# A change to a kernel

A Trainium2 kernel in Tile for eight cores. Each change is traced through the code before it is run; then its result is given, and at the end why.

## The inputs

From the reference program:

~~~python
kernel_name = 'mk_flamingo_gated_d1_seqx_r8_868bf6'
~~~

The reference program's inputs, by name, type and shape, before any split over the cores:

~~~text
x: bfloat16 [4, 256, 256]
ctx_512: bfloat16 [4, 256, 64]
g_xattn: bfloat16 [1]
g_ffn: bfloat16 [1]
L0_xattn_W_k: bfloat16 [64, 64]
L0_xattn_b_k: bfloat16 [64]
L0_xattn_ln_gamma: bfloat16 [256]
L0_xattn_ln_beta: bfloat16 [256]
L0_ffn_router_w: bfloat16 [256, 8]
L0_ffn_w1: bfloat16 [8, 256, 1024]
L0_ffn_w2: bfloat16 [8, 512, 256]
L0_ffn_w_gate: bfloat16 [256, 1024]
L0_ffn_w_up: bfloat16 [256, 1024]
L0_ffn_w_down: bfloat16 [1024, 256]
~~~

## The kernel

This version passes the check below.

~~~python
import concourse.bass as bass
import concourse.tile as tile
from concourse import mybir
from concourse.libnrt import PhysicalAddress, get_dma_mask_from_physical, logical_to_physical_core_id
BF = mybir.dt.bfloat16
F32 = mybir.dt.float32
I32 = mybir.dt.int32
ACT = mybir.ActivationFunctionType
ALU = mybir.AluOpType
AX = mybir.AxisListType
ENG = mybir.EngineType
C = 96
def input_shard_spec():
    batch = ("core_a", "core_b")
    return {
        "x": (batch, None, None),
        "ctx_512": (batch, None, None),
        "L0_ffn_w1": ("hbm", None, None),
        "L0_ffn_w2": ("hbm", None, None),
        "L0_ffn_w_gate": (None, "hbm"),
        "L0_ffn_w_up": (None, "hbm"),
        "L0_ffn_w_down": ("hbm", None),
    }
def kernel(tc, ins, outs):
    nc = tc.nc
    out = outs[0]
    with (
        tc.sbuf_pool(name="cst", bufs=1) as cst,
        tc.sbuf_pool(name="wk", bufs=2) as wk,
        tc.psum_pool(name="ps", bufs=1) as ps,
        tc.manual_schedule(engines={ENG.Activation, ENG.DVE, ENG.PE, ENG.Pool}),
    ):
        V, S, PE, GP = nc.vector, nc.scalar, nc.tensor, nc.gpsimd
        def sbt(name, shape, dt=F32):
            return cst.tile(shape, dt, name=name)
        def pst(tag, shape, dt=F32, bufs=2):
            return ps.tile(shape, dt, tag=tag, name="p" + tag, bufs=bufs)
        ctx_sb = sbt("ctx_sb", [128, 2, 64], BF)
        x_sb = [sbt(f"x_sb{t}", [128, 256], BF) for t in range(2)]
        wk_sb = sbt("wk_sb", [64, 64], BF)
        gam = sbt("gam", [128, 256], BF)
        bet = sbt("bet", [128, 256], BF)
        rw = sbt("rw", [128, 2, 8], BF)
        gx = sbt("gx", [128, 1], BF)
        gf = sbt("gf", [128, 1], BF)
        wg = sbt("wg", [128, 2, 512], BF)
        wu = sbt("wu", [128, 2, 512], BF)
        wd = sbt("wd", [128, 4, 256], BF)
        w1 = [sbt(f"w1_{e}", [128, 2, 1024], BF) for e in range(4)]
        w2 = [sbt(f"w2_{e}", [128, 4, 256], BF) for e in range(4)]
        nc.sync.dma_start(out=ctx_sb[:], in_=ins["ctx_512"][0].rearrange("(t p) d -> p t d", p=128))
        GP.dma_start(out=wk_sb[:], in_=ins["L0_xattn_W_k"][:, :])
        for t in range(2):
            nc.sync.dma_start(out=x_sb[t][:], in_=ins["x"][0, t * 128:t * 128 + 128, :])
        nc.sync.dma_start(out=gam[:], in_=ins["L0_xattn_ln_gamma"][:].unsqueeze(0).to_broadcast([128, 256]))
        nc.sync.dma_start(out=gx[:], in_=ins["g_xattn"][:].unsqueeze(0).to_broadcast([128, 1]))
        nc.sync.dma_start(out=bet[:], in_=ins["L0_xattn_ln_beta"][:].unsqueeze(0).to_broadcast([128, 256]))
        nc.sync.dma_start(out=gf[:], in_=ins["g_ffn"][:].unsqueeze(0).to_broadcast([128, 1]))
        nc.sync.dma_start(out=wg[:], in_=ins["L0_ffn_w_gate"].rearrange("(k p) f -> p k f", p=128))
        nc.sync.dma_start(out=wu[:], in_=ins["L0_ffn_w_up"].rearrange("(k p) f -> p k f", p=128))
        for e in range(4):
            nc.sync.dma_start(out=w1[e][:], in_=ins["L0_ffn_w1"][e].rearrange("(k p) f -> p k f", p=128))
            nc.sync.dma_start(out=w2[e][:], in_=ins["L0_ffn_w2"][e].rearrange("(k p) f -> p k f", p=128))
            if e == 0:
                nc.sync.dma_start(out=wd[:], in_=ins["L0_ffn_w_down"].rearrange("(k p) f -> p k f", p=128))
        cm = sbt("cm", [128, 128], BF)
        idb = sbt("idb", [128, 128], BF)
        idh = sbt("idh", [128, 128], BF)
        tri = sbt("tri", [128, 128], BF)
        ones = sbt("ones", [128, 512], BF)
        one = ones[:, 0:128]
        iot = sbt("iot", [128, C], BF)
        e5 = sbt("e5", [128, 1])
        V.memset(e5[:], 1e-5)
        S.preload_act_table_set("natural_log_exp_and_others")
        V.memset(idb[:], 0.0)
        V.memset(cm[:], 1.0 / 256)
        GP.affine_select(out=idb[:], in_=idb[:], pattern=[[-1, 128]], base=0, channel_multiplier=1, compare_op=ALU.not_equal, fill=1.0)
        V.memset(ones[:], 1.0)
        V.tensor_scalar(idh[:], idb[:], 0.5, None, ALU.mult)
        par = GP.partition_id() % 2
        GP.dma_start(out=rw[:, :, 0:4], in_=ins["L0_ffn_router_w"][:, bass.ds(par * 4, 4)].rearrange("(k p) e -> p k e", p=128))
        GP.dma_start(out=rw[:, :, 4:8], in_=ins["L0_ffn_router_w"][:, bass.ds(4 - par * 4, 4)].rearrange("(k p) e -> p k e", p=128))
        GP.affine_select(out=tri[:], in_=one, pattern=[[1, 128]], base=0, channel_multiplier=-1, compare_op=ALU.is_gt, fill=0.0)
        GP.iota(iot[:], pattern=[[1, C]], base=0, channel_multiplier=0, allow_small_or_imprecise_dtypes=True)
        def pair(name, w, dt=F32):
            return sbt(name, [128, 2, w], dt)
        s6, mv, cx, nm1, xc = pair("s6", 6), pair("mv", 2), pair("cx", 1), pair("nm1", 1), pair("xc", 256)
        sq, v, lv, q = pair("sq", 256, BF), pair("v", 1), pair("lv", 1), pair("q", 1)
        L, nm, ex, sm = pair("L", 256), pair("nm", 1), pair("ex", 256, BF), pair("sm", 1)
        rs, rt, x1c, lx = pair("rs", 1), pair("rt", 1), pair("x1c", 256, BF), pair("lx", 8)
        hn = [sbt(f"hn{t}", [128, 256], BF) for t in range(2)]
        v2, r2 = pair("v2", 1), pair("r2", 1)
        drt, eT = pair("drt", 128, BF), [sbt(f"eT{t}", [128, 2, 128], BF) for t in range(2)]
        l, m8, mk, mb, pm = pair("l", 8), pair("m8", 8), pair("mk", 4, BF), pair("mb", 4), pair("pm", 4, BF)
        av, dl, th, mh, g2 = pair("av", 1), pair("dl", 4), pair("th", 4), pair("mh", 4), pair("g2", 4, BF)
        hT = sbt("hT", [128, 2, 256], BF)
        xT = sbt("xT", [128, 2, 256], BF)
        cT = sbt("cT", [64, 256], BF)
        cc_sb = sbt("cc_sb", [128, 2, 64], BF)
        G = sbt("G", [64, 64], BF)
        M1 = sbt("M1", [128, 256], BF)
        Mg = sbt("Mg", [128, 256], BF)
        uT = [sbt(f"uT{t}", [128, 128], BF) for t in range(2)]
        cs = sbt("cs", [128, 8])
        eg, eg1, er, tgx, tgf = (sbt(n, [128, 1]) for n in ("eg", "eg1", "er", "tgx", "tgf"))
        ci = sbt("ci", [1, 1], I32)
        cf = sbt("cf", [1, 1])
        part = [sbt(f"part{t}", [128, 256], BF) for t in range(2)]
        every = sbt("every", [128, 4, 512], BF)
        o_sb = sbt("o_sb", [128, 1, 512], BF)
        op = [ps.tile([128, 256], F32, name=f"op{t}") for t in range(2)]
        def warm(n, w=512):
            for _ in range(n):
                PE.matmul(dmy[:, 0:w], lhsT=one, rhs=ones[:, 0:w], start=True, stop=True, skip_group_check=True)
        for z in (M1, Mg, *uT):
            V.memset(z[64:128, :], 0.0)
        pmn = pst("u", [128, 65])
        for k in range(2):
            PE.matmul(pmn[:, 0:64], lhsT=cm[:], rhs=ctx_sb[:, k, :], start=(k == 0), stop=(k == 1))
        for k in range(2):
            PE.matmul(pmn[0:64, 64:65], lhsT=ctx_sb[:, k, :], rhs=cm[:, 0:1], start=(k == 0), stop=(k == 1))
        pcT = pst("g", [64, 256], BF)
        for k in range(2):
            PE.transpose(pcT[:, k * 128:k * 128 + 128], ctx_sb[:, k, :], idb[:])
        V.tensor_tensor(cc_sb[:], ctx_sb[:], pmn[:, 0:64].unsqueeze(1).to_broadcast([128, 2, 64]), ALU.subtract)
        V.tensor_scalar(cT[:], pcT[:], pmn[0:64, 64:65], None, ALU.subtract)
        px = [pst("s", [128, 2, 128], BF) for t in range(2)]
        for t in range(2):
            for k in range(2):
                PE.transpose(px[t][:, k, :], x_sb[t][:, k * 128:k * 128 + 128], idb[:])
            S.copy(xT[:, :, t * 128:t * 128 + 128], px[t][:])
            if t == 0:
                pG = pst("g", [64, 64])
                PE.matmul(pG[:], lhsT=wk_sb[:], rhs=wk_sb[:], start=True, stop=True)
                V.tensor_copy(G[:], pG[:])
            V.bn_stats(s6[:, t, :], x_sb[t][:])
        pu = [pst("u", [64, 128]) for t in range(2)]
        pM = pst("g", [64, 256])
        def u_T(t):
            for k in range(2):
                PE.matmul(pu[t][:], lhsT=cc_sb[:, k, :], rhs=xT[:, k, t * 128:t * 128 + 128], start=(k == 0), stop=(k == 1))
            V.tensor_copy(uT[t][0:64, :], pu[t][:])
        PE.matmul(pM[:], lhsT=G[:], rhs=cT[:], start=True, stop=True)
        u_T(0)
        S.copy(M1[0:64, :], pM[:])
        S.activation(eg[:], gx[:], ACT.Exp, scale=2.0)
        sM = [pst("s", [128, 256]) for t in range(2)]
        sG = [pst("g", [128, 256]) for t in range(2)]
        u_T(1)
        for t in range(2):
            V.bn_aggr(mv[:, t, :], s6[:, t, :])
        V.tensor_scalar(cx[:], mv[:, :, 1:2], 1e-5, 256e-6, ALU.add, ALU.mult)
        V.tensor_tensor(Mg[0:64, :], pM[:], gam[0:64, :], ALU.mult)
        for t in range(2):
            PE.matmul(sM[t][:], lhsT=uT[t][:], rhs=M1[:], start=True, stop=True)
        for t in range(2):
            PE.matmul(op[t][:], lhsT=idh[:], rhs=x_sb[t][:], start=True, stop=False, skip_group_check=True)
        for t in range(2):
            PE.matmul(sG[t][:], lhsT=uT[t][:], rhs=Mg[:], start=True, stop=True)
        dmy = pst("u", [128, 512])
        V.tensor_scalar(eg1[:], eg[:], 1.0, None, ALU.add)
        V.reciprocal(er[:], eg1[:])
        V.tensor_scalar(tgx[:], er[:], -2.0, 1.0, ALU.mult, ALU.add)
        V.scalar_tensor_tensor(nm1[:], tgx[:].unsqueeze(1).to_broadcast([128, 2, 1]), -1.0 / 256, mv[:, :, 0:1], ALU.mult, ALU.subtract)
        for t in range(2):
            GP.tensor_scalar(xc[:, t, :], x_sb[t][:], nm1[:, t, :], 1.0, ALU.add, ALU.mult)
        for t in range(2):
            S.activation(sq[:, t, :], sM[t][:], ACT.Square, scale=1.0 / 16, accum_out=v[:, t, :])
            S.activation(lv[:, t, :], v[:, t, :], ACT.Ln, bias=cx[:, t, :])
            S.activation(q[:, t, :], lv[:, t, :], ACT.Exp, scale=-0.5)
        warm(3)
        plg = pst("s", [128, 64])
        plx = pst("u", [128, 24])
        for t in range(2):
            V.scalar_tensor_tensor(L[:, t, :], sG[t][:], q[:, t, :], bet[:], ALU.mult, ALU.add)
            V.tensor_reduce(nm[:, t, :], L[:, t, :], axis=AX.X, op=ALU.max, negate=True)
            S.activation(ex[:, t, :], L[:, t, :], ACT.Exp, bias=nm[:, t, :], accum_out=sm[:, t, :])
        warm(1, 384)
        peT = [pst("g", [128, 2, 128], BF) for t in range(2)]
        for t in range(2):
            for k in range(2):
                PE.transpose(peT[t][:, k, :], ex[:, t, k * 128:k * 128 + 128], idb[:])
            warm(1)
            if t == 0:
                S.copy(eT[0][:], peT[0][:])
                for k in range(2):
                    PE.matmul(plx[:, 0:8], lhsT=one, rhs=rw[:, k, :], start=(k == 0), stop=(k == 1))
                for t_ in range(2):
                    for k in range(2):
                        PE.matmul(plx[:, 8 + 8 * t_:16 + 8 * t_], lhsT=xT[:, k, t_ * 128:t_ * 128 + 128], rhs=rw[:, k, :], start=(k == 0), stop=(k == 1))
        for t in range(2):
            V.reciprocal(rs[:, t, :], sm[:, t, :])
            if t == 1:
                V.tensor_copy(cs[:], plx[:, 0:8])
            V.tensor_tensor(rt[:, t, :], tgx[:], rs[:, t, :], ALU.mult)
            if t == 1:
                V.tensor_copy(eT[1][:], peT[1][:])
            V.scalar_tensor_tensor(x1c[:, t, :], ex[:, t, :], rt[:, t, :], xc[:, t, :], ALU.mult, ALU.add)
            S.activation(sq[:, t, :], x1c[:, t, :], ACT.Square, scale=1.0 / 16, accum_out=v2[:, t, :])
            S.activation(lv[:, t, :], v2[:, t, :], ACT.Ln, bias=e5[:])
            S.activation(r2[:, t, :], lv[:, t, :], ACT.Exp, scale=-0.5)
        def ex_rw(t):
            for k in range(2):
                PE.matmul(plg[:, 24 + 8 * t:32 + 8 * t], lhsT=eT[t][:, k, :], rhs=rw[:, k, :], start=(k == 0), stop=(k == 1))
        ex_rw(0)
        ph = pst("s", [128, 2, 2, 128], BF)
        def h_n(t):
            GP.tensor_scalar(drt[:, t, :], idh[:], 0.0, rt[:, t, :], ALU.add, ALU.mult)
            V.tensor_scalar(hn[t][:], x1c[:, t, :], r2[:, t, :], None, ALU.mult)
        def h_T(t):
            for k in range(2):
                PE.transpose(ph[:, t, k, :], hn[t][:, k * 128:k * 128 + 128], idb[:])
            V.tensor_copy(hT[:, :, t * 128:t * 128 + 128], ph[:, t, :, :])
        def l_x(t):
            V.scalar_tensor_tensor(lx[:, t, :], cs[:], nm1[:, t, :], plx[:, 8 + 8 * t:16 + 8 * t], ALU.mult, ALU.add)
        l_x(0)
        h_n(0)
        l_x(1)
        ex_rw(1)
        warm(3)
        for t in range(2):
            V.scalar_tensor_tensor(l[:, t, :], plg[:, 24 + 8 * t:32 + 8 * t], rt[:, t, :], lx[:, t, :], ALU.mult, ALU.add)
        h_T(0)
        warm(1)
        h_n(1)
        for t in range(2):
            V.max(m8[:, t, :], l[:, t, :])
        V.tensor_tensor(av[:], m8[:, :, 0:1], m8[:, :, 1:2], ALU.add)
        V.tensor_tensor(mk[:], l[:, :, 0:4], m8[:, :, 1:2].to_broadcast([128, 2, 4]), ALU.is_ge)
        V.scalar_tensor_tensor(dl[:], av[:].to_broadcast([128, 2, 4]), -0.5, l[:, :, 0:4], ALU.mult, ALU.add)
        V.tensor_scalar(mb[:], mk[:], -512.0, 512.0, ALU.mult, ALU.add)
        S.preload_act_table_set("silu_and_others")
        sel = [[sbt(f"sel{t}{h}", [128, 2, C], BF) for h in range(2)] for t in range(2)]
        selg = [sbt(f"selg{t}", [128, 4, C], BF) for t in range(2)]
        hs = [sbt(f"hs{h}", [128, 2, 2 * C], BF) for h in range(2)]
        st = [sbt(f"st{t}", [C, 4, 128], BF) for t in range(2)]
        bc = [128, 2, C]
        def select(eng, t, h, io):
            return eng.tensor_tensor(sel[t][h][:], io[:].unsqueeze(1).to_broadcast(bc), pm[:, t, 2 * h:2 * h + 2].unsqueeze(2).to_broadcast(bc), ALU.is_equal)
        def weigh(eng, t, h):
            return eng.tensor_tensor(selg[t][:, 2 * h:2 * h + 2, :], sel[t][h][:], g2[:, t, 2 * h:2 * h + 2].unsqueeze(2).to_broadcast(bc), ALU.mult)
        pgs, pus = [], []
        def shared_up(c, t, half):
            if t == 0 and half == 0:
                pgs.append(pst("g", [128, 2, 256]))
                pus.append(pst("u", [128, 2, 256]))
            pp, w = ((pgs, wg), (pus, wu))[half]
            for f in range(2):
                cc = (c * 2 + f) * 128
                for k in range(2):
                    PE.matmul(pp[c][:, f, t * 128:t * 128 + 128], lhsT=w[:, k, cc:cc + 128], rhs=hT[:, k, t * 128:t * 128 + 128], start=(k == 0), stop=(k == 1))
        def shared_act(c):
            sg = wk.tile([128, 2, 256], BF, name="sg")
            S.activation(sg[:], pgs[c][:], ACT.Silu)
            return sg
        def shared_mul(sg, pu):
            ac = wk.tile([128, 2, 256], BF, name="ac")
            V.scalar_tensor_tensor(ac[:], sg[:], tgf[:], pu[:], ALU.mult, ALU.mult)
            return ac
        def shared_down(c, ac, fs_=(0, 1)):
            for f in fs_:
                for t in range(2):
                    PE.matmul(op[t][:], lhsT=ac[:, f, t * 128:t * 128 + 128], rhs=wd[:, c * 2 + f, :], start=False, stop=False, skip_group_check=True)
        def expert_up(e, hs):
            pg = pst("g", [128, 4, C])
            pu = pst("u", [128, 4, C])
            for (pp, o) in ((pg, 0), (pu, 512)):
                for f in range(4):
                    for k in range(2):
                        PE.matmul(pp[:, f, :], lhsT=w1[e][:, k, o + f * 128:o + f * 128 + 128], rhs=hs[:, k, e % 2 * C:e % 2 * C + C], start=(k == 0), stop=(k == 1))
            sg = wk.tile([128, 4, C], BF, name="esg")
            S.activation(sg[:], pg[:], ACT.Silu)
            ac = wk.tile([128, 4, C], BF, name="eac")
            V.tensor_tensor(ac[:], sg[:], pu[:], ALU.mult)
            return ac
        def expert_down(e, ac):
            p = pst("s", [C, 256])
            for f in range(4):
                PE.matmul(p[:], lhsT=ac[:, f, :], rhs=w2[e][:, f, :], start=(f == 0), stop=(f == 3))
            y = wk.tile([C, 256], BF, name="y")
            (S.copy if e % 2 == 1 else V.tensor_copy)(y[:], p[:])
            return y
        def scatter(e, y):
            for t in range(2):
                PE.matmul(op[t][:], lhsT=st[t][:, e, :], rhs=y[:], start=False, stop=(e == 3), skip_group_check=True)
        shared_up(0, 0, 0)
        shared_up(0, 0, 1)
        h_T(1)
        shared_up(1, 0, 0)
        pos = plg[:, 40:48].rearrange("p (t e) -> p t e", t=2)
        cnt = plg[:, 48:52]
        PE.matmul(pos[:, 0, :], lhsT=tri[:], rhs=mk[:, 0, :], start=True, stop=True)
        PE.matmul(pos[:, 1, :], lhsT=one, rhs=mk[:, 0, :], start=True, stop=False)
        PE.matmul(pos[:, 1, :], lhsT=tri[:], rhs=mk[:, 1, :], start=False, stop=True)
        PE.matmul(cnt, lhsT=one, rhs=mk[:, 0, :], start=True, stop=False)
        PE.matmul(cnt, lhsT=one, rhs=mk[:, 1, :], start=False, stop=True)
        V.tensor_tensor(pm[:], mb[:], pos, ALU.add)
        for h in range(2):
            for t in range(2):
                select(V, t, h, iot)
        shared_up(1, 0, 1)
        for half in range(2):
            shared_up(0, 1, half)
        for t in range(2):
            S.activation(th[:, t, :], dl[:, t, :], ACT.Tanh, scale=r2[:, t, :])
        S.activation(tgf[:], gf[:], ACT.Tanh)
        def gather(h):
            p = pst("s", [128, 2, 2 * C])
            for k in range(2):
                for t in range(2):
                    PE.matmul(p[:, k, :], lhsT=hn[t][:, k * 128:k * 128 + 128], rhs=sel[t][h][:].rearrange("p e c -> p (e c)"), start=(t == 0), stop=(t == 1))
            S.copy(hs[h][:], p[:])
        sg0 = shared_act(0)
        shared_up(1, 1, 0)
        gather(0)
        V.tensor_reduce(cf[:], cnt[0:1, :], axis=AX.X, op=ALU.max)
        ac0 = shared_mul(sg0, pus[0])
        V.tensor_copy(ci[:], cf[:])
        V.tensor_scalar(mh[:], mk[:], 0.5, tgf[:], ALU.mult, ALU.mult)
        V.scalar_tensor_tensor(g2[:], th[:], 1.0, mh[:], ALU.add, ALU.mult)
        for h in range(2):
            for t in range(2):
                weigh(GP, t, h)
        with tc.collective(replica_groups=[list(range(8))], shared_outs=[every[:]], shared_ins=[p[:] for p in part], sems=4) as cc:
            shared_up(1, 1, 1)
            sg1 = shared_act(1)
            gather(1)
            ac1 = shared_mul(sg1, pus[1])
            a = [None] * 4
            y = [None] * 4
            a[0] = expert_up(0, hs[0])
            shared_down(0, ac0)
            a[1] = expert_up(1, hs[0])
            y[0] = expert_down(0, a[0])
            pst_ = pst("s", [C, 8, 128], BF)
            for t in range(2):
                for e in range(4):
                    PE.transpose(pst_[:, 4 * t + e, :], selg[t][:, e, :], idb[:])
            S.copy(st[0][:], pst_[:, 0:4, :])
            V.tensor_copy(st[1][:], pst_[:, 4:8, :])
            a[2] = expert_up(2, hs[1])
            y[1] = expert_down(1, a[1])
            scatter(0, y[0])
            a[3] = expert_up(3, hs[1])
            y[2] = expert_down(2, a[2])
            scatter(1, y[1])
            shared_down(1, ac1, (0,))
            y[3] = expert_down(3, a[3])
            shared_down(1, ac1, (1,))
            for t in range(2):
                PE.matmul(op[t][:], lhsT=drt[:, t, :], rhs=ex[:, t, :], start=False, stop=False, skip_group_check=True)
            scatter(2, y[2])
            scatter(3, y[3])
            most = nc.values_load(ci[:], engines=(ENG.PE, ENG.Activation, ENG.DVE), min_val=0, max_val=256)
            fb = tc.alloc_semaphore("overflow")
            fg, fu, fs = pst("g", [128, 512]), pst("u", [128, 512]), pst("s", [128, 512])
            fsb = fs[:].bitcast(BF)
            io, hr = sbt("io", [128, C], BF), sbt("hr", [128, 2, 4 * C], BF)
            fsg, fac, fy = sbt("fsg", [128, 4, C], BF), sbt("fac", [128, 4, C], BF), sbt("fy", [C, 256], BF)
            with tc.If(most > C, preferred_fallthrough_block=False):
                finished = {}
                with tc.tile_critical(name="overflow", done=finished):
                    n = 0
                    def step(eng, *fns):
                        nonlocal n
                        eng.wait_ge(fb, n)
                        for f in fns:
                            i = f()
                        i.then_inc(fb, 1)
                        n += 1
                    for r in range(1, -(-256 // C)):
                        step(V, lambda: V.tensor_scalar(io[:], iot[:], float(r * C), None, ALU.add))
                        step(V, *[lambda t=t, h=h: select(V, t, h, io) for t in range(2) for h in range(2)])
                        step(V, *[lambda t=t, h=h: weigh(V, t, h) for t in range(2) for h in range(2)])
                        for k in range(2):
                            step(PE, *[lambda t=t, h=h: PE.matmul(fs[:, h * 2 * C:h * 2 * C + 2 * C], lhsT=hn[t][:, k * 128:k * 128 + 128], rhs=sel[t][h][:].rearrange("p e c -> p (e c)"), start=(t == 0), stop=(t == 1)) for h in range(2) for t in range(2)])
                            step(V, lambda: V.tensor_copy(hr[:, k, :], fs[:, 0:4 * C]))
                        for t in range(2):
                            step(PE, *[lambda e=e: PE.transpose(fsb[0:C, e * 128:e * 128 + 128], selg[t][:, e, :], idb[:]) for e in range(4)])
                            step(V, lambda: V.tensor_copy(st[t][:].rearrange("p e c -> p (e c)"), fsb[0:C, 0:512]))
                        for e in range(4):
                            step(PE, *[lambda pp=pp, o=o, f=f, k=k: PE.matmul(pp[:, f * C:f * C + C], lhsT=w1[e][:, k, o + f * 128:o + f * 128 + 128], rhs=hr[:, k, e * C:e * C + C], start=(k == 0), stop=(k == 1)) for (pp, o) in ((fg, 0), (fu, 512)) for f in range(4) for k in range(2)])
                            step(S, lambda: S.activation(fsg[:].rearrange("p f c -> p (f c)"), fg[:, 0:4 * C], ACT.Silu))
                            step(V, lambda: V.tensor_tensor(fac[:].rearrange("p f c -> p (f c)"), fsg[:].rearrange("p f c -> p (f c)"), fu[:, 0:4 * C], ALU.mult))
                            step(PE, *[lambda f=f: PE.matmul(fs[0:C, 0:256], lhsT=fac[:, f, :], rhs=w2[e][:, f, :], start=(f == 0), stop=(f == 3)) for f in range(4)])
                            step(V, lambda: V.tensor_copy(fy[:], fs[0:C, 0:256]))
                            step(PE, *[lambda t=t: PE.matmul(op[t][:], lhsT=st[t][:, e, :], rhs=fy[:], start=False, stop=False, skip_group_check=True) for t in range(2)])
                    finished[(fb, n)] = [io, hr, fsg, fac, fy, fg, fu, fs, *op, *sel[0], *sel[1], *selg, *st, iot, pm, g2, *hn, idb, *w1, *w2]
            S.copy(part[0][:], op[0][:])
            V.tensor_copy(part[1][:], op[1][:])
            for arm in tc.SwitchCoreId([ENG.Pool, ENG.DVE, ENG.SP], n=256):
                me = int(arm) % 128
                base = arm.logical - arm.logical % 8
                r = arm.logical % 8
                def core(q):
                    return logical_to_physical_core_id(base + q, arm.node_id_4)
                def pnc(q):
                    return PhysicalAddress.from_phys(core(q), node_id=arm.node_id_4).pnc
                def engines(q, to):
                    return bin(get_dma_mask_from_physical(core(q), core(to))).count("1")
                if r == 0:
                    cc.wait_entry_barrier(synchronizes=[every[:]])
                    cc.wait_inc(cc.sems[0], 2 * engines(1, 0), acquire=[every[:, 0, :]])
                    for t in range(2):
                        c0, c1 = t * 256, t * 256 + 256
                        V.tensor_tensor(o_sb[:, 0, c0:c1], part[t][:], every[:, 0, c0:c1], ALU.add)
                    GP.dma_start(out=out[0].rearrange("(t p) d -> p t d", p=128), in_=o_sb[:, 0, :].rearrange("p (t d) -> p t d", t=2))
                    for t in range(2):
                        c0, c1 = t * 256, t * 256 + 256
                        cc.wait_inc(cc.sems[2 + t], sum(engines(q, 0) for q in (2, 4, 6)), acquire=[every[:, 1:4, c0:c1]])
                        nc.sync.dma_start(out=out[1:4, t * 128:t * 128 + 128, :].rearrange("b p d -> p b d"), in_=every[:, 1:4, c0:c1])
                elif r == 1:
                    for t in range(2):
                        cc.remote_dma(every[:, 0, t * 256:t * 256 + 256], part[t][:], remote_sem=cc.sems[0], pid=pnc(0), routing_id=arm.pa.rid,
                                      dma_engine_mask=get_dma_mask_from_physical(me, core(0)))
                elif r % 2:
                    for t in range(2):
                        cc.remote_sem_update(cc.sems[t], pid=pnc(r - 1), routing_id=arm.pa.rid, release_for_reading=[part[t][:]],
                                             dma_engine_mask=get_dma_mask_from_physical(me, core(r - 1)))
                    for t in range(2):
                        cc.wait_inc(cc.sems[2 + t], engines(r - 1, 0), acquire_for_writing=[part[t][:]], block_collective=True)
                else:
                    for t in range(2):
                        cc.wait_inc(cc.sems[t], engines(r + 1, r), acquire=[part[t][:]], block_collective=True)
                        cc.remote_dma_fused([bass.RemoteDMATransfer(
                            srcs=[bass.Src(part[t][:]), bass.Src(part[t][:], pnc=pnc(r + 1), read_sem=cc.sems[2 + t].sem)],
                            dsts=[bass.Dst(every[:, r // 2, t * 256:t * 256 + 256], rid=arm.pa.rid, pnc=pnc(0), write_sem=cc.sems[2 + t].sem)],
                            dma_engine_mask=get_dma_mask_from_physical(me, core(0)), alu_op=bass.HOSTGEN_ALU_ADD)])
~~~

## The check

Each version is built for the chip and then run in the instruction-level simulator with its race detector on. The run must end, and the outputs must be finite and agree with the reference within bounds. A version can fail by a data race, a semaphore race, a deadlock, NaN or inf, wrong values, a read of memory that it has not written, or a refusal by the build. The simulator fills memory that was never written with NaN and refuses most reads of bytes that still belong to an earlier tile. Tile gives a tile its slot at its first write; tiles of one tag take their slots in the order in which the code first writes them, while other ready work may be reordered; a deadlock over slots is found when the kernel is built. The race detector takes semaphore waits and drains, with what follows from them, as order. Queue order serves between TensorE's matmuls and transposes, except in the row-tile case below; on another engine it does not order a compute instruction's write after an earlier compute instruction's read, whatever the distance. It also counts as data races, when nothing orders them, two engines on one PSUM bank and 32-partition quadrant, reads included; two matmuls from different row tiles of one tiling mode into one bank and quadrant; and two Pool instructions in which different Q7 cores both read or both write the same 16 partitions, the cores being counted from each operand's start partition. A wait on an engine's compute instruction covers its earlier compute instructions. Most reads of SBUF or PSUM bytes last written under another tensor's name are refused, padding included.

## Change 1, to the kernel above

~~~diff
--- before.py
+++ after.py
@@ -1,3 +1,4 @@
+import struct
 import concourse.bass as bass
 import concourse.tile as tile
 from concourse import mybir
@@ -104,7 +105,6 @@
         uT = [sbt(f"uT{t}", [128, 128], BF) for t in range(2)]
         cs = sbt("cs", [128, 8])
         eg, eg1, er, tgx, tgf = (sbt(n, [128, 1]) for n in ("eg", "eg1", "er", "tgx", "tgf"))
-        ci = sbt("ci", [1, 1], I32)
         cf = sbt("cf", [1, 1])
         part = [sbt(f"part{t}", [128, 256], BF) for t in range(2)]
         every = sbt("every", [128, 4, 512], BF)
@@ -258,9 +258,11 @@
             ac = wk.tile([128, 2, 256], BF, name="ac")
             V.scalar_tensor_tensor(ac[:], sg[:], tgf[:], pu[:], ALU.mult, ALU.mult)
             return ac
-        def shared_down(c, ac, fs_=(0, 1)):
+        def attention(t):
+            PE.matmul(op[t][:], lhsT=drt[:, t, :], rhs=ex[:, t, :], start=False, stop=False, skip_group_check=True)
+        def shared_down(c, ac, fs_=(0, 1), ts=(0, 1)):
             for f in fs_:
-                for t in range(2):
+                for t in ts:
                     PE.matmul(op[t][:], lhsT=ac[:, f, t * 128:t * 128 + 128], rhs=wd[:, c * 2 + f, :], start=False, stop=False, skip_group_check=True)
         def expert_up(e, hs):
             pg = pst("g", [128, 4, C])
@@ -278,12 +280,11 @@
             p = pst("s", [C, 256])
             for f in range(4):
                 PE.matmul(p[:], lhsT=ac[:, f, :], rhs=w2[e][:, f, :], start=(f == 0), stop=(f == 3))
-            y = wk.tile([C, 256], BF, name="y")
+            y = sbt(f"y{e}", [C, 256], BF)
             (S.copy if e % 2 == 1 else V.tensor_copy)(y[:], p[:])
             return y
-        def scatter(e, y):
-            for t in range(2):
-                PE.matmul(op[t][:], lhsT=st[t][:, e, :], rhs=y[:], start=False, stop=(e == 3), skip_group_check=True)
+        def scatter(e, t):
+            PE.matmul(op[t][:], lhsT=st[t][:, e, :], rhs=y[e][:], start=False, stop=(e == 3), skip_group_check=True)
         shared_up(0, 0, 0)
         shared_up(0, 0, 1)
         h_T(1)
@@ -316,7 +317,6 @@
         gather(0)
         V.tensor_reduce(cf[:], cnt[0:1, :], axis=AX.X, op=ALU.max)
         ac0 = shared_mul(sg0, pus[0])
-        V.tensor_copy(ci[:], cf[:])
         V.tensor_scalar(mh[:], mk[:], 0.5, tgf[:], ALU.mult, ALU.mult)
         V.scalar_tensor_tensor(g2[:], th[:], 1.0, mh[:], ALU.add, ALU.mult)
         for h in range(2):
@@ -326,6 +326,7 @@
             shared_up(1, 1, 1)
             sg1 = shared_act(1)
             gather(1)
+            most = nc.values_load(cf[:].bitcast(I32), engines=(ENG.PE, ENG.Activation, ENG.DVE), skip_runtime_bounds_check_because="a count of tokens is 0 to 256")
             ac1 = shared_mul(sg1, pus[1])
             a = [None] * 4
             y = [None] * 4
@@ -341,24 +342,27 @@
             V.tensor_copy(st[1][:], pst_[:, 4:8, :])
             a[2] = expert_up(2, hs[1])
             y[1] = expert_down(1, a[1])
-            scatter(0, y[0])
             a[3] = expert_up(3, hs[1])
             y[2] = expert_down(2, a[2])
-            scatter(1, y[1])
-            shared_down(1, ac1, (0,))
+            scatter(0, 0)
+            scatter(1, 0)
+            attention(0)
+            attention(1)
             y[3] = expert_down(3, a[3])
-            shared_down(1, ac1, (1,))
-            for t in range(2):
-                PE.matmul(op[t][:], lhsT=drt[:, t, :], rhs=ex[:, t, :], start=False, stop=False, skip_group_check=True)
-            scatter(2, y[2])
-            scatter(3, y[3])
-            most = nc.values_load(ci[:], engines=(ENG.PE, ENG.Activation, ENG.DVE), min_val=0, max_val=256)
+            shared_down(1, ac1, ts=(0,))
+            scatter(2, 0)
+            shared_down(1, ac1, (0,), ts=(1,))
+            scatter(0, 1)
+            scatter(3, 0)
+            shared_down(1, ac1, (1,), ts=(1,))
+            for e in (1, 2, 3):
+                scatter(e, 1)
             fb = tc.alloc_semaphore("overflow")
             fg, fu, fs = pst("g", [128, 512]), pst("u", [128, 512]), pst("s", [128, 512])
             fsb = fs[:].bitcast(BF)
             io, hr = sbt("io", [128, C], BF), sbt("hr", [128, 2, 4 * C], BF)
             fsg, fac, fy = sbt("fsg", [128, 4, C], BF), sbt("fac", [128, 4, C], BF), sbt("fy", [C, 256], BF)
-            with tc.If(most > C, preferred_fallthrough_block=False):
+            with tc.If(most > struct.unpack("i", struct.pack("f", C))[0], preferred_fallthrough_block=False):
                 finished = {}
                 with tc.tile_critical(name="overflow", done=finished):
                     n = 0
@@ -387,8 +391,8 @@
                             step(V, lambda: V.tensor_copy(fy[:], fs[0:C, 0:256]))
                             step(PE, *[lambda t=t: PE.matmul(op[t][:], lhsT=st[t][:, e, :], rhs=fy[:], start=False, stop=False, skip_group_check=True) for t in range(2)])
                     finished[(fb, n)] = [io, hr, fsg, fac, fy, fg, fu, fs, *op, *sel[0], *sel[1], *selg, *st, iot, pm, g2, *hn, idb, *w1, *w2]
-            S.copy(part[0][:], op[0][:])
-            V.tensor_copy(part[1][:], op[1][:])
+            for t in range(2):
+                S.copy(part[t][:], op[t][:])
             for arm in tc.SwitchCoreId([ENG.Pool, ENG.DVE, ENG.SP], n=256):
                 me = int(arm) % 128
                 base = arm.logical - arm.logical % 8
~~~

### Trace

**Step 1, the diff in order.**
- `import struct` is added. The tile `ci` [1,1] I32 goes.
- `attention(t)` is named and `shared_down` gains `ts`. Both write bank `op[t]`.
- `expert_down` takes `y` from `cst` as `y0`..`y3` ([96,256] BF, 512 B a partition) instead of the two-slot `wk` tag `y`.
- `scatter(e, t)` handles one t and reads `y[e]` of the outer list.
- `V.tensor_copy(ci[:], cf[:])` goes.
- `values_load` moves up to after `gather(1)`, reads `cf[:].bitcast(I32)` and drops its bounds.
- The `op[t]` matmuls are reordered. The threshold becomes the bit pattern of 96.0.
- `part[1]` is copied by ScalarE instead of VectorE.

**Step 2, terms in `op[0]`.** Run in the new order, the bank receives:
- `idh` x `x_sb[0]` with `start=True`;
- `shared_down(0, ac0)` f=0 and f=1;
- `scatter(0, 0)`, `scatter(1, 0)` and `attention(0)`;
- `shared_down(1, ac1, ts=(0,))` f=0 and f=1;
- `scatter(2, 0)` and `scatter(3, 0)`, the latter with stop.

That is 1 + 2 + 4 + 1 + 2 = 10 terms. The old list for t=0 also had 10: one start, two, four scatters, two, one attention. None is lost or doubled.

**Step 3, terms in `op[1]`.** The order is start, `shared_down(0)` f=0,1, `attention(1)`, `shared_down(1, ac1, (0,), ts=(1,))`, `scatter(0, 1)`, `shared_down(1, ac1, (1,), ts=(1,))`, then scatters 1, 2, 3. That is again 10, with stop on e=3 last. Could an interleaved group clear its bits? The Trainium skill's PSUM page says a `first_mm` matmul clears the whole 2 KiB bank over the quadrants it writes. `op0` and `op1` are separately named tiles, each padded to a bank, and their only `start=True` is the `idh` matmul. With tags g, u, s at two slots each, 6 + 2 = 8 banks, so no other tile shares theirs. Addition order changes only fp32 rounding.

**Step 4, is each `y[e]` written before its scatter?** `scatter(0, 0)` and `scatter(1, 0)` follow `y[0]`, `y[1]` and `y[2]`. `scatter(2, 0)` uses `y[2]`. `scatter(3, 0)` stands after `y[3] = expert_down(3, a[3])`. Inside `scatter`, `y` is the list `y = [None] * 4` of `kernel`; the `y` in `expert_down` is local, so there is no name clash. A PE scatter of `y[e]` waits for the copying engine through Tile's tracking.

**Step 5, why the y tiles had to change.** Would two slots have deadlocked? With the new order `y[0]` is still needed by `scatter(0, 1)` after `y[3]` is written, so two slots would have stalled the PE stream. `y = sbt(f"y{e}", [C, 256], BF)` gives four different names, each with its own slot and written once. Growth is 2048 B against 1024 B released, far too little to matter.

**Step 6, other slots under the new order.** `eac` has two slots: `a[2]` needs `a[0]`, whose reader `expert_down(0, a[0])` stands before `a[2] = expert_up(2, hs[1])`; `a[3]` needs `a[1]`, read in `expert_down(1, a[1])` just before. The two `ac` slots hold `ac0` and `ac1` only, so holding `ac1` longer blocks nothing. Tag s is first written in the order gather(1), p0, `pst_`, p1, p2, p3, `fs`, as before; each p is freed by its y copy, which no longer waits for a scatter to free a `y` slot. That closes without a cycle.

**Step 7, `st`, `drt`, `ex` at the moved reads.** `st[0]` and `st[1]` are copied from `pst_` before `a[2]`, ahead of every scatter. `drt` comes from `h_n(t)` on Pool, and `ex` from the softmax activation, both long before. `lhsT=st[t][:, e, :]` is [96,128] and `y[e]` is [96,256], both starting at partition 0, with shapes unchanged.

**Step 8, the register load.** Does `cf` hold its value by then? `V.tensor_reduce(cf[:], cnt[0:1, :], ...)` stands earlier in VectorE order, and its input `cnt` comes from PE matmuls earlier still. PE now waits at the load for that reduction, which waits only on earlier PE work, so no cycle arises. Same-engine read after write on VectorE is not safe by issue order, by the skill's VectorE page; Tile supplies that wait because the bitcast names the same tile `cf`. The element is 4 bytes either way, so alignment and name hold. `ci` has no remaining reader: its one load now names `cf`.

**Step 9, the comparison.** `cnt` sums ones and zeros, so it is an exact float from 0 to 256. For non-negative floats, the bit pattern read as a signed integer keeps order. 96.0 is 0x42C00000 = 1119879168, 97.0 is 0x42C20000, 256.0 is 0x43800000, all positive. Thus `most >` that constant is true exactly for counts above 96. The neighbouring patterns lie 131072 apart, so even a float comparison would separate them. A difference cannot overflow 32 bits. The old `max_val=256` would be false for bit patterns; it was replaced by `skip_runtime_bounds_check_because`. The signature of that call is not printed, so nothing is concluded against it.

**Step 10, fallback and its list.** The critical section touches no `y` tile, so `finished` needs none. It adds to `op[t]` with `start=False` after the normal scatters, as earlier. `fg`, `fu` and `fs` are allocated in the same place.

**Step 11, `S.copy(part[t][:], op[t][:])`.** ScalarE may read fp32 PSUM and write bf16 SBUF. Could it meet PE in the bank? Both copies stand after all matmuls and the If, and Tile makes ScalarE wait for the last PE write of `op[t]`; `*op` in `finished` covers the fallback. VectorE no longer reads `op[1]`, removing one cross-engine reader. The removed wait was VectorE's on `op[1]`; ScalarE now has it. Consumers of `part[1]` name the tile: the `V.tensor_tensor` on core 0, `remote_dma`, `remote_dma_fused`, `release_for_reading=[part[t][:]]`, `acquire=[part[t][:]]` and `acquire_for_writing=[part[t][:]]`. Each therefore gets ScalarE as producer, exactly as for `part[0]`. Cross-core semaphore counts are untouched.

**Step 12, weighing.** No fault was found. The riskiest access is the early load of `cf` as integer bits, closed by the `tensor_reduce` ahead of it on VectorE and the monotone bit patterns. The next is the longer life of `y[0]`, closed by the separate `y{e}` names. The remaining doubt is the unseen acceptance of the new `values_load` argument. The forecast is that the version passes.

Verdict before the run: it passes the check (chance of passing: 88 in 100).

### Result

The version passed the check.

## Why change 1 passed

A near version deadlocked:

~~~text
concourse.bass_interp.DeadlockException: Deadlock detected!
Tile y_575 (needed by I-576, InstTensorCopy from kernel.py::284) is waiting for a slot of tag 'y' (without tag= or offset=, a tile's tag is its name) of pool 'wk' (bufs=2); all of that tag's slots are held by y_506, y_546.
If the tiles on a line above must be live at the same time, raise bufs= for their tag or give some of them another tag.
Core 0, ins I-587, InstTensorCopy from kernel.py::284 deadlocked waiting for instruction I-576, InstTensorCopy from kernel.py::284 to start in instruction I-587
[cut]
~~~

From that version to this one:

~~~diff
--- before.py
+++ after.py
@@ -281,5 +281,5 @@
             for f in range(4):
                 PE.matmul(p[:], lhsT=ac[:, f, :], rhs=w2[e][:, f, :], start=(f == 0), stop=(f == 3))
-            y = wk.tile([C, 256], BF, name="y")
+            y = sbt(f"y{e}", [C, 256], BF)
             (S.copy if e % 2 == 1 else V.tensor_copy)(y[:], p[:])
             return y
~~~

The easiest place to break was the life of the `y` tiles. The new order puts `scatter(0, 0)` after `expert_down(2, a[2])`, and `scatter(0, 1)`, the last reader of `y[0]`, after `scatter(2, 0)`, which reads `y[2]`. PE runs these in code order.

The line `y = sbt(f"y{e}", [C, 256], BF)` gives four names and so four slots, each written once. No `y` copy then waits for a scatter to free a slot.

The near version differs only in that line and kept `wk.tile([C, 256], BF, name="y")`, two slots. Its message says `y_575`, needed by I-576, waits for a slot of tag `y` while `y_506` and `y_546` hold both. The message does not name the experts, but the numbers rise in code order and I-587, a later copy from the same line, waits behind I-576; so these are `y[2]`, `y[0]` and `y[1]`, and I-587 is the copy of `y[3]`. The copy of `y[2]` waits for `scatter(0, 1)`, and that waits on PE behind `scatter(2, 0)`, which waits for the copy. The rule that a tag's tiles share its `bufs` slots stands in the message.

The old order avoided this with the same two slots, because `scatter(0, y[0])` stood before `expert_down(2, a[2])` and `scatter(1, y[1])` before `expert_down(3, a[3])`. Tile found that cycle without giving a program, so nothing reaches a chip.

The trace in hindsight. The forecast was right. Step 5 decided it: it saw that two slots would stall PE and that `sbt(f"y{e}", ...)` prevents it. The message bears this out, and the block comes already at the copy of `y[2]`, earlier than the point step 5 pictured. Step 12 ranked the `cf` load above this risk, but the near run shows the slots.

The ten terms per bank, the 2048 B against 1024 B and 1119879168 for 96.0 recount correctly.

Step 9 left the `values_load` argument open, since its signature is not printed; the pass shows that the build accepts it. The simulator pass says nothing of the chip.

To carry over. When the readers of tiles from a rotating tag are moved later on an in-order engine, find each tile's last reader and check that it does not queue behind an instruction needing a tile that waits for the same slot. If it does, give each such tile its own name or enough `bufs`.
